# A change to a kernel

A Trainium2 kernel in Tile. Each change is traced through the code before it is run; then its result is given, and at the end why.

## The inputs

The reference program's inputs, by name, type and shape:

~~~text
L0_attn_x: float32 [2, 2048, 256]
L0_attn_lambdas: float32 [6, 1, 1, 256]
L0_attn_k_A: float32 [256, 64]
L0_attn_k_B: float32 [64, 256]
L0_attn_g_A: float32 [256, 128]
L0_attn_g_B: float32 [128, 256]
L0_attn_w_A: float32 [256, 64]
L0_attn_w_B: float32 [64, 256]
L0_attn_w_miu: float32 [1, 1, 256]
L0_attn_a_A: float32 [256, 64]
L0_attn_a_B: float32 [64, 256]
L0_attn_a_time: float32 [1, 1, 256]
L0_attn_x_A: float32 [256, 192]
L0_attn_x_B: float32 [6, 32, 256]
L0_attn_x_miu: float32 [1, 1, 256]
L0_attn_x_time: float32 [4, 64]
L0_attn_gn_gamma: float32 [256]
L0_attn_gn_beta: float32 [256]
L0_attn_rW: float32 [256, 256]
L0_attn_kW: float32 [256, 256]
L0_attn_vW: float32 [256, 256]
L0_attn_oW: float32 [256, 256]
L0_ffn_wi: float32 [1024, 256]
L0_ffn_bi: float32 [1024]
L0_ffn_wo: float32 [256, 1024]
L0_ffn_bo: float32 [256]
L0_ffn_lora_A: float32 [8, 16, 256]
L0_ffn_lora_B: float32 [8, 1024, 16]
L0_ffn_gate_w: float32 [8, 256]
L0_ffn_gate_b: float32 [8]
~~~

## The kernel

This version passes the check below.

~~~python
import math
from contextlib import ExitStack
import concourse.bass as bass
import concourse.tile as tile
from concourse import mybir
from concourse.masks import make_identity
from concourse._compat import with_exitstack
F32 = mybir.dt.float32
U8 = mybir.dt.uint8
AF = mybir.ActivationFunctionType
ALU = mybir.AluOpType
AX = mybir.AxisListType
P = 128
B, T, C = 2, 2048, 256
H, HS = 4, 64
DFF, E, R = 1024, 8, 16
L = 64
SUP = 256
NK = SUP // (B * L)
NCH = SUP // L
LEVELS = [1, 2, 4, 8, 16, 32]
LMAX = LEVELS[-1]
LN_EPS = 1e-5
GN_EPS = 1e-5 * H
DW = 66
LOG_TINY = -87.3365
CV = {"lam": 0, "x_miu": 6, "w_miu": 7, "a_time": 8, "x_time": 9}
@with_exitstack
def timemix_gated_by_lora_experts(ctx: ExitStack, tc: tile.TileContext, a: dict, out: bass.AP):
    nc = tc.nc
    PS = bass.MemoryType.PSUM
    const = ctx.enter_context(tc.tile_pool(name="const", bufs=1))
    wp = ctx.enter_context(tc.tile_pool(name="weights", bufs=1))
    hold = ctx.enter_context(tc.tile_pool(name="hold", bufs=1))
    sb2 = ctx.enter_context(tc.tile_pool(name="sb2", bufs=2))
    sb1 = ctx.enter_context(tc.tile_pool(name="sb1", bufs=1))
    ps_f = ctx.enter_context(tc.tile_pool(name="ps_f", bufs=4, space=PS))
    ps_inv = ctx.enter_context(tc.tile_pool(name="ps_inv", bufs=1, space=PS))
    ps_ch = ctx.enter_context(tc.tile_pool(name="ps_ch", bufs=1, space=PS))
    def psf(name):
        return ps_f.tile([P, 512], F32, tag="f", name=name)
    def t512(tag, name, bufs=None):
        return sb2.tile([P, 2, SUP], F32, tag=tag, name=name, bufs=bufs)
    ctx.enter_context(tc.manual_schedule(engines={mybir.EngineType.PE}))
    columns = [0]
    def matmul(out, lhsT, rhs, **kw):
        n = math.prod(rhs.shape[1:])
        side_by_side = (2 if lhsT.shape[0] <= 64 else 1) * (2 if lhsT.shape[1] <= 64 else 1)
        columns[0] += max(n, lhsT.shape[1]) // side_by_side
        nc.tensor.matmul(out, lhsT, rhs, **kw)
    def transpose(out, in_):
        columns[0] += P // 2
        nc.tensor.transpose(out, in_, ident)
    xin = a["x"].rearrange("(b n k p) c -> b n p k c", b=B, k=NK, p=L)
    xout = out.rearrange("b (n k p) c -> b n p k c", k=NK, p=L)
    NBLK = B * T // SUP
    xs_t = {}
    def half(b):
        return slice(L * b, L * b + L)
    def load_x(i):
        if i < NBLK and i not in xs_t:
            t = sb2.tile([P, NK, C], F32, tag="x", name=f"x{i}", bufs=4)
            for b in range(B):
                nc.sync.dma_start(out=t[half(b)], in_=xin[b, i])
            xs_t[i] = t
    load_x(0)
    cvec = const.tile([P, 2, 10], F32, name="cvec")
    nc.sync.dma_start(out=cvec, in_=a["cvec"].rearrange("(m p) j -> p m j", p=P))
    gateb = const.tile([P, E], F32, name="gateb")
    nc.sync.dma_start(out=gateb, in_=a["gate_b"].partition_broadcast(P))
    def weight(name, rows=P):
        src = a[name]
        k, n = src.shape[0] // rows, src.shape[1]
        t = wp.tile([rows, k, n], F32, name=f"w_{name}")
        nc.sync.dma_start(out=t, in_=src.rearrange("(k p) n -> p k n", p=rows))
        return t
    xA = weight("x_A")
    xB = weight("x_B", 96)
    lgT = weight("lgT")
    wkA = weight("wkA")
    wkB = weight("wkB")
    rWT = weight("rWT")
    kWT = weight("kWT")
    wiT = weight("wiT")
    lBT = weight("lBT")
    load_x(1)
    aA = weight("a_A")
    aB = wp.tile([P, C], F32, name="w_a_B")
    for b in range(2):
        nc.sync.dma_start(out=aB[half(b)], in_=a["a_B"])
    gA = weight("g_A")
    vWT = weight("vWT")
    gB = weight("g_B")
    woT = weight("woT")
    oWT = weight("oWT")
    biT = const.tile([P, DFF // P], F32, name="biT")
    nc.sync.dma_start(out=biT, in_=a["bi"].rearrange("(k p) -> p k", p=P), allow_slow_non_contiguous=True)
    gamma = const.tile([P, C], F32, name="gamma")
    nc.sync.dma_start(out=gamma, in_=a["gn_gamma"].partition_broadcast(P))
    beta = const.tile([P, C], F32, name="beta")
    nc.sync.dma_start(out=beta, in_=a["gn_beta"].partition_broadcast(P))
    bo2 = const.tile([P, C], F32, name="bo2")
    nc.sync.dma_start(out=bo2, in_=a["bo"].partition_broadcast(P))
    nc.vector.tensor_scalar(bo2, bo2, 2.0, None, ALU.mult)
    ident = const.tile([P, P], F32, name="ident")
    make_identity(nc, ident)
    eye = const.tile([P, L], F32, name="eye")
    for b in range(B):
        nc.vector.tensor_copy(eye[half(b)], ident[half(b), half(b)])
    ones = const.tile([P, P], F32, name="ones")
    nc.gpsimd.memset(ones, 1.0)
    lower = const.tile([P, E, E], F32, name="lower")
    nc.gpsimd.memset(lower, 1.0)
    nc.gpsimd.affine_select(out=lower, in_=lower, compare_op=ALU.is_gt, fill=0.0, base=0,
                            pattern=[[1, E], [-1, E]], channel_multiplier=0)
    mask = const.tile([P, len(LEVELS), LMAX], U8, name="mask")
    maskT = const.tile([P, len(LEVELS), LMAX], U8, name="maskT")
    def constants():
        yield "F"
        for t in STbuf:
            nc.gpsimd.memset(t, 0.0)
        for t in Dbuf + M1buf:
            nc.vector.memset(t, 0.0)
            yield "F"
        for m, second in ((mask, 0), (maskT, 1)):
            mf = hold.tile([P, len(LEVELS) * LMAX], F32, name=f"mf{second}")
            nc.gpsimd.memset(mf, 1.0)
            for li, h in enumerate(LEVELS):
                n, lo = LMAX // h, second * h
                for b in range(B):
                    mv = mf[half(b), li * LMAX : (li + 1) * LMAX].rearrange("p (n h) -> p n h", h=h)
                    nc.gpsimd.affine_select(out=mv, in_=mv, compare_op=ALU.is_ge, fill=0.0, base=-lo,
                                            pattern=[[-2 * h, n], [0, h]], channel_multiplier=1)
                    nc.gpsimd.affine_select(out=mv, in_=mv, compare_op=ALU.is_ge, fill=0.0, base=lo + h - 1,
                                            pattern=[[2 * h, n], [0, h]], channel_multiplier=-1)
                if li % 2:
                    yield "F"
            nc.vector.tensor_copy(m, mf.rearrange("p (l c) -> p l c", c=LMAX))
        yield None
    def mask_of(m, li, h, k):
        n = LMAX // h
        v = m[:, li, :].rearrange("p (n h) -> p n h", h=h)
        return v.unsqueeze(1).broadcast_to([P, k, n, h])
    def runs(ap, h, which):
        d = len(ap.shape)
        if d == 2:
            return ap.rearrange("p (n w h) -> p n w h", w=2, h=h)[:, :, which, :]
        return ap.rearrange("p m (n w h) -> p m n w h", w=2, h=h)[:, :, :, which, :]
    xtsel = const.tile([P, 2, H], F32, name="xtsel")
    nc.gpsimd.memset(xtsel, 0.0)
    for c in range(2):
        for par in range(2):
            rows = slice(64 * par, 64 * par + 64)
            nc.vector.tensor_copy(xtsel[rows, c, 2 * c + par : 2 * c + par + 1],
                                  cvec[rows, c, CV["x_time"] : CV["x_time"] + 1])
    def cv(name, c, j=0):
        k = CV[name] + j
        return cvec[:, c, k : k + 1]
    Dbuf = [hold.tile([P, 2, 8 * NK, DW], F32, name=f"D{j}") for j in range(2)]
    M1buf = [hold.tile([P, NK * H, L], F32, name=f"M1_{j}") for j in range(2)]
    STbuf = [hold.tile([P, 2, B, L], F32, name=f"ST_{j}") for j in range(2)]
    first = hold.tile([P, 2, NCH, L], F32, name="first")
    nc.gpsimd.memset(first, 0.0)
    xT_last = [first]
    data = {}
    state = [0]
    count = {"M1": 0}
    def take(bufs, kind):
        count[kind] += 1
        return bufs[count[kind] % len(bufs)]
    def normed(i):
        q = data[i] = {}
        load_x(i + 1)
        xt = q["x"] = xs_t.pop(i)
        st = sb1.tile([P, NK, 6], F32, tag="bst", name=f"bst{i}")
        mv = sb1.tile([P, NK, 2], F32, tag="bmv", name=f"bmv{i}")
        for k in range(NK):
            nc.vector.bn_stats(st[:, k, :], xt[:, k, :])
            nc.vector.bn_aggr(mv[:, k, :], st[:, k, :])
        rstd = sb1.tile([P, NK], F32, tag="rstd", name=f"rstd{i}")
        nc.vector.tensor_scalar(rstd, mv[:, :, 1], LN_EPS, None, ALU.add)
        nc.scalar.activation(rstd, rstd, AF.Sqrt)
        nc.vector.reciprocal(rstd, rstd)
        xn = q["xn"] = sb1.tile([P, 2, SUP], F32, tag="xn", name=f"xn{i}")
        for k in range(NK):
            nc.vector.tensor_scalar(xn[:, k, :], xt[:, k, :], mv[:, k, 0:1], rstd[:, k : k + 1],
                                    ALU.subtract, ALU.mult)
    def turned(i):
        q = data[i]
        xTp = psf(f"xTp{i}").rearrange("p (c t) -> p c t", c=2)
        for c in range(2):
            for k in range(NK):
                transpose(xTp[:, c, k * P : (k + 1) * P], q["xn"][:, k, c * P : (c + 1) * P])
        xT = q["xT"] = sb2.tile([P, 2, SUP], F32, tag="xT", name=f"xT{i}", bufs=3)
        nc.scalar.copy(xT, xTp)
        dx = q["dx"] = sb1.tile([P, 2, SUP], F32, tag="dx", name=f"dx{i}")
        xj = xT.rearrange("p c (j t) -> p c j t", t=L)
        dj = dx.rearrange("p c (j t) -> p c j t", t=L)
        xm_, dm = xT.rearrange("p c (j t) -> p (c j) t", t=L), dx.rearrange("p c (j t) -> p (c j) t", t=L)
        nc.gpsimd.tensor_sub(dm[:, :, 1:], xm_[:, :, 0 : L - 1], xm_[:, :, 1:])
        nc.gpsimd.tensor_sub(dj[:, :, B:, 0:1], xj[:, :, 0 : NCH - B, L - 1 : L], xj[:, :, B:, 0:1])
        before = xT_last[0]
        nc.gpsimd.tensor_sub(dj[:, :, 0:B, 0:1], before[:, :, NCH - B :, L - 1 : L], xj[:, :, 0:B, 0:1])
        xT_last[0] = xj
        xm = q["xm"] = sb1.tile([P, 2, SUP], F32, tag="xm", name=f"xm{i}")
        for c in range(2):
            nc.vector.scalar_tensor_tensor(xm[:, c, :], dx[:, c, :], cv("x_miu", c), xT[:, c, :],
                                           ALU.mult, ALU.add)
    def front(i):
        yield "F"
        if i == 0:
            normed(0)
            turned(0)
        q = data[i]
        xT, xm, dx = q["xT"], q["xm"], q["dx"]
        lgp = psf(f"lgp{i}")[:, : NK * (P + E)].rearrange("p (k r) -> p k r", k=NK)
        for k in range(NK):
            for c in range(2):
                matmul(lgp[:, k, :], xT[:, c, k * P : (k + 1) * P], lgT[:, c, :], start=(c == 0), stop=(c == 1))
        lg = sb1.tile([P, NK, E], F32, tag="lg", name=f"lg{i}")
        nc.vector.tensor_tensor(lg, lgp[:, :, P:], gateb.unsqueeze(1).broadcast_to([P, NK, E]), ALU.add)
        low = q["low"] = sb2.tile([P, NK, P], F32, tag="low", name=f"low{i}")
        nc.scalar.copy(low, lgp[:, :, 0:P])
        yield "F"
        mixp = psf(f"mixp{i}").rearrange("p (m t) -> p m t", m=2)
        for m in range(2):
            for c in range(2):
                matmul(mixp[:96, m, :], xA[:, c, m * 96 : (m + 1) * 96], xm[:, c, :],
                       start=(c == 0), stop=(c == 1))
        mix = sb1.tile([96, 2, SUP], F32, tag="mix", name=f"mix{i}")
        nc.scalar.activation(mix, mixp[:96], AF.Tanh)
        mx = sb1.tile([P, NK], F32, tag="mx", name=f"mx{i}")
        nc.vector.tensor_reduce(mx, lg, AX.X, ALU.max)
        for k in range(NK):
            nc.vector.tensor_scalar(lg[:, k, :], lg[:, k, :], mx[:, k : k + 1], LOG_TINY,
                                    ALU.subtract, ALU.max)
        ex = sb1.tile([P, NK, E], F32, tag="ex", name=f"ex{i}")
        nc.scalar.activation(ex, lg, AF.Exp)
        gt = sb1.tile([P, NK, E, E], F32, tag="gt", name=f"gt{i}")
        ge = sb1.tile([P, NK, E, E], F32, tag="ge", name=f"ge{i}")
        other = lg.unsqueeze(2).broadcast_to([P, NK, E, E])
        own = lg.unsqueeze(3).broadcast_to([P, NK, E, E])
        nc.vector.tensor_tensor(gt, other, own, ALU.is_gt)
        nc.vector.tensor_tensor(ge, other, own, ALU.is_ge)
        nc.vector.tensor_tensor(ge, ge, lower.unsqueeze(1).broadcast_to([P, NK, E, E]), ALU.mult)
        nc.vector.tensor_tensor(gt, gt, ge, ALU.max)
        rank = sb1.tile([P, NK, E], F32, tag="rank", name=f"rank{i}")
        nc.vector.tensor_reduce(rank, gt, AX.X, ALU.add)
        oh = q["oh"] = sb2.tile([P, NK, 2, E], F32, tag="oh", name=f"oh{i}")
        for s in range(2):
            nc.vector.tensor_scalar(oh[:, :, s, :], rank, float(s), None, ALU.is_equal)
        den = sb1.tile([P, NK], F32, tag="den", name=f"den{i}")
        nc.vector.tensor_reduce(den, ex, AX.X, ALU.add)
        nc.vector.reciprocal(den, den)
        nc.vector.scalar_tensor_tensor(ex, rank, 2.0, ex, ALU.is_lt, ALU.mult)
        vsum = q["vsum"] = sb2.tile([P, NK], F32, tag="vsum", name=f"vsum{i}")
        nc.vector.tensor_reduce(vsum, ex, AX.X, ALU.add)
        nc.vector.tensor_tensor(vsum, vsum, den, ALU.mult)
        def mixed(*groups):
            mp = [psf(f"miu{i}_{g}").rearrange("p (c t) -> p c t", c=2) for g in groups]
            for c in range(2):
                for g, p in zip(groups, mp):
                    r0, m = 32 * (g % 3), g // 3
                    matmul(p[:, c, :], xB[r0 : r0 + 32, m, c * P : (c + 1) * P], mix[r0 : r0 + 32, m, :],
                           start=True, stop=True)
            xds = []
            for g, p in zip(groups, mp):
                xd = t512("ta", f"xd{i}_{g}", 6)
                for c in range(2):
                    nc.vector.scalar_tensor_tensor(xd[:, c, :], p[:, c, :], cv("lam", c, g), dx[:, c, :],
                                                   ALU.add, ALU.mult)
                nc.gpsimd.tensor_add(xd, xd, xT)
                xds.append(xd)
            return xds
        def project(w, src, name):
            p = psf(name).rearrange("p (c t) -> p c t", c=2)
            for co in range(2):
                for c in range(2):
                    matmul(p[:, co, :], w[:, c, co * P : (co + 1) * P], src[:, c, :],
                           start=(c == 0), stop=(c == 1))
            return p
        AR = q["AR"] = sb2.tile([P, 2, 516], F32, tag="AR", name=f"AR{i}", bufs=3)
        BK = q["BK"] = sb2.tile([P, 2, 2 * SUP], F32, tag="BK", name=f"BK{i}", bufs=3)
        rv = AR[:, 1, 1:513].rearrange("p (c t) -> p c t", c=2)
        av = AR[:, 0, 0:512].rearrange("p (c t) -> p c t", c=2)
        bv = BK[:, 0, :].rearrange("p (c t) -> p c t", c=2)
        kv = BK[:, 1, :].rearrange("p (c t) -> p c t", c=2)
        yield "M"
        xw, xk = mixed(1, 2)
        yield "M"
        xr, xa = mixed(0, 4)
        yield "F"
        wkp = psf(f"wkp{i}")[:, :SUP]
        for c in range(2):
            for j, src in ((0, xw), (1, xk)):
                matmul(wkp[half(j), :], wkA[:, c, half(j)], src[:, c, :], start=(c == 0), stop=(c == 1))
        wk = sb1.tile([P, SUP], F32, tag="wk", name=f"wk{i}")
        nc.scalar.activation(wk, wkp, AF.Tanh)
        aap = psf(f"aap{i}")[:, :P]
        for c in range(2):
            for j in range(2):
                matmul(aap[half(j), :], aA[:, c, :], xa[:, c, j * P : (j + 1) * P], start=(c == 0), stop=(c == 1))
        aa = sb1.tile([P, P], F32, tag="aa", name=f"aa{i}")
        nc.scalar.copy(aa, aap)
        yield "F"
        nc.scalar.copy(rv, project(rWT, xr, f"rp{i}"))
        yield "F"
        kp = ps_ch.tile([P, 2, 512], F32, tag="ch", name=f"kp{i}")
        for co in range(2):
            for c in range(2):
                matmul(kp[:, co, 0:SUP], kWT[:, c, co * P : (co + 1) * P], xk[:, c, :], start=(c == 0), stop=False)
        zp = psf(f"zp{i}").rearrange("p (c t) -> p c t", c=2)
        for co in range(2):
            for dst, j in ((zp[:, co, :], 0), (kp[:, co, 0:SUP], 1)):
                matmul(dst, wkB[half(j), 0, co * P : (co + 1) * P], wk[half(j), :], start=(j == 0), stop=True)
        agp = [psf(f"agp{i}")[:, 0 : 2 * P].rearrange("p (c t) -> p c t", c=2), kp[:, :, SUP : SUP + P]]
        for co in range(2):
            for j in range(2):
                matmul(agp[j][:, co, :], aB[half(j), co * P : (co + 1) * P], aa[half(j), :], start=True, stop=True)
        kp = kp[:, :, 0:SUP]
        kraw = sb1.tile([P, 2, SUP], F32, tag="kraw", name=f"kraw{i}")
        nc.scalar.copy(kraw, kp)
        ksq = sb1.tile([P, 2, SUP], F32, tag="ksq", name=f"ksq{i}")
        nc.scalar.activation(ksq, kp, AF.Square)
        dec = q["dec"] = sb2.tile([P, 2 * SUP], F32, tag="dec", name=f"dec{i}")
        dec3 = dec.rearrange("p (c t) -> p c t", c=2)
        for co in range(2):
            nc.scalar.activation(dec3[:, co, :], zp[:, co, :], AF.Sigmoid, bias=cv("w_miu", co))
        ag = sb1.tile([P, 2, SUP], F32, tag="ag", name=f"ag{i}")
        for co in range(2):
            for j in range(2):
                nc.scalar.activation(ag[:, co, j * P : (j + 1) * P], agp[j][:, co, :], AF.Sigmoid,
                                     bias=cv("a_time", co))
        nc.gpsimd.tensor_add(ksq[:, 0, :], ksq[:, 0, :], ksq[:, 1, :])
        nc.vector.tensor_scalar(dec, dec, 2.0**-114, math.exp(-0.5), ALU.max, ALU.mult)
        yield "M"
        xg, xv = mixed(5, 3)
        yield "F"
        ssp = psf(f"ssp{i}")[:, :SUP]
        matmul(ssp, ones, ksq[:, 0, :], start=True, stop=True)
        rn = sb1.tile([P, SUP], F32, tag="rn", name=f"rn{i}")
        nc.vector.tensor_scalar(rn, ssp, 1e-24, None, ALU.max)
        nc.vector.reciprocal(rn, rn)
        yield "F"
        ggp = psf(f"ggp{i}")[:, :SUP]
        for c in range(2):
            matmul(ggp, gA[:, c, :], xg[:, c, :], start=(c == 0), stop=(c == 1))
        gg = q["gg"] = sb2.tile([P, SUP], F32, tag="gg", name=f"gg{i}", bufs=3)
        nc.scalar.activation(gg, ggp, AF.Tanh)
        nc.scalar.activation(rn, rn, AF.Sqrt)
        sq = t512("ta", f"sq{i}", 6)
        nc.scalar.activation(sq, dec3, AF.Sqrt)
        kn = t512("ta", f"kn{i}", 6)
        nc.gpsimd.tensor_mul(kn, kraw, rn.unsqueeze(1).broadcast_to([P, 2, SUP]))
        nc.scalar.mul(av, kn, -1.0)
        nc.vector.scalar_tensor_tensor(bv, ag, 2.0, kn, ALU.mult, ALU.mult)
        nc.gpsimd.tensor_mul(kv, kn, sq)
        yield "F"
        vp = psf(f"vp{i}").rearrange("p (k c) -> p k c", k=NK)
        for k in range(NK):
            for c in range(2):
                matmul(vp[:, k, :], xv[:, c, k * P : (k + 1) * P], vWT[:, c, :],
                       start=(c == 0), stop=(c == 1))
        V = q["V"] = sb2.tile([P, NK, C], F32, tag="V", name=f"V{i}", bufs=3)
        nc.scalar.copy(V, vp)
        rk = t512("ta", f"rk{i}", 6)
        nc.gpsimd.tensor_mul(rk, kn, rv)
        if i + 1 < NBLK:
            normed(i + 1)
            yield "F"
            turned(i + 1)
        yield "F"
        bop = psf(f"bop{i}")[:, : NK * H].rearrange("p (k h) -> p k h", h=H)
        for k in range(NK):
            for c in range(2):
                matmul(bop[:, k, :], rk[:, c, k * P : (k + 1) * P], xtsel[:, c, :],
                       start=(c == 0), stop=(c == 1))
        bon = q["bon"] = sb2.tile([P, NK * H], F32, tag="bon", name=f"bon{i}", bufs=3)
        nc.vector.tensor_copy(bon, bop.rearrange("p k h -> p (k h)"))
        yield None
    def levels(i):
        q = data[i]
        AR, BK = q["AR"], q["BK"]
        D = q["D"] = Dbuf[i % 2]
        X = sb1.tile([P, NK * H, L], F32, tag="X", name=f"X{i}")
        Z = q["Z"] = sb2.tile([P, NK * H, L], F32, tag="Z", name=f"Z{i}")
        def blocks():
            for k in range(NK):
                for pair in range(2):
                    for b in range(B):
                        for par in range(2):
                            yield k, pair, b, par, half(par), ((pair * NK + k) * B + b) * L
        def products(li, h):
            levp = [psf(f"lev{i}_{h}_{par}").rearrange("p (m q n h) -> p m q n h", m=4 * NK, q=2, h=h)
                    for par in range(2)]
            for key in range(2):
                for k, pair, b, par, rows, c0 in blocks():
                    matmul(levp[par][half(b), (k * 2 + pair) * 2 + key], BK[rows, key, c0 : c0 + L],
                           runs(AR[rows, :, c0 : c0 + L], h, 1), start=True, stop=True)
            for par in range(2):
                nc.vector.copy_predicated(
                    runs(D[:, par, :, 0:L], h, 1), mask_of(mask, li, h, 8 * NK),
                    levp[par].rearrange("p m q n h -> p (m q) n h"))
        def last_queries():
            lp = [psf(f"last{i}_{par}")[:, 0 : 4 * NK].unsqueeze(2) for par in range(2)]
            for key in range(2):
                for k, pair, b, par, rows, c0 in blocks():
                    matmul(lp[par][half(b), (k * 2 + pair) * 2 + key, :], BK[rows, key, c0 : c0 + L],
                           AR[rows, 1, c0 + L : c0 + L + 1], start=True, stop=True)
            for par in range(2):
                nc.vector.tensor_copy(
                    D[:, par].rearrange("p (m q) v -> p m q v", q=2)[:, :, 1, L : L + 1], lp[par])
        def decay_on(h):
            np_ = SUP // h
            bpv = q["bp"].rearrange("p (n w) -> p n w", w=2)
            first = bpv[:, :, 0:1].unsqueeze(1).broadcast_to([P, 2, np_, h])
            second = bpv[:, :, 1:2].unsqueeze(1).broadcast_to([P, 2, np_, h])
            ka = runs(BK, h, 0)
            nc.gpsimd.tensor_mul(ka, ka, second)
            qa = runs(AR[:, :, 0 : 2 * SUP], h, 1)
            nc.vector.tensor_tensor(qa, qa, first, ALU.mult)
            nbp = sb2.tile([P, np_], F32, tag=f"bp{2 * h}", name=f"bp{i}_{2 * h}", bufs=3 if h == LMAX else 1)
            nc.gpsimd.tensor_mul(nbp, bpv[:, :, 0], bpv[:, :, 1])
            q["bp"] = nbp
        def each():
            for e in range(H):
                for k in range(NK):
                    for b in range(B):
                        yield e, k, b, k * H + e
        def inv_tile(name):
            t = ps_inv.tile([P, NK, 512], F32, tag="inv", name=name).rearrange("p k (e v) -> p (k e) v", e=H)
            return t[:, :, 0:LMAX], t[:, :, LMAX : LMAX + L]
        def by_run(t, h):
            return t.rearrange("p m (n h) -> p m n h", h=h)
        def first_inverse():
            nt = ps_inv.tile([P, 2, 512], F32, tag="inv", name=f"n{i}")[:, :, 0 : NK * 2 * LMAX]
            nt = nt.rearrange("p z (m n) -> p z m n", n=LMAX)
            for k, pair, b, par, rows, c0 in blocks():
                matmul(nt[half(b), par, k * 2 + pair, :], AR[rows, 0, c0 : c0 + L],
                       runs(BK[rows, 0, c0 : c0 + L], 1, 0).squeeze(2), start=True, stop=True)
            for par in range(2):
                xv = X.rearrange("p (m z) (n w) -> p z m n w", z=2, w=2)[:, par, :, :, 0]
                nc.vector.copy_predicated(xv, maskT[:, 0, :].unsqueeze(1).broadcast_to([P, NK * 2, LMAX]),
                                          nt[:, par])
        def transposed(zt):
            for e, k, b, m in each():
                matmul(zt[half(b ^ k), m], X[half(b), m, :], eye[half(b)], start=True, stop=True)
        def inverse1(li, h, m1):
            m1 = by_run(m1, h)
            for e, k, b, m in each():
                matmul(m1[half(b ^ k), m], D[half(b), e % 2, (k * 2 + e // 2) * 4, 0:L],
                       runs(X[half(b), m, :], h, 0), start=True, stop=True)
        def inverse2(li, h, xp):
            xp, M1 = by_run(xp, h), q["M1"]
            for e, k, b, m in each():
                matmul(xp[half(b), m], Z[half(b ^ k), m, :], runs(M1[half(b ^ k), m, :], h, 0),
                       start=True, stop=True)
            nc.vector.copy_predicated(runs(X, h, 0), mask_of(maskT, li, h, NK * H), xp)
        def last_inverse(li, h, zp):
            zp, M1 = by_run(zp, h), q["M1"]
            for e, k, b, m in each():
                matmul(zp[half(b), m], M1[half(b), m, :], runs(Z[half(b), m, :], h, 1),
                       start=True, stop=True)
            nc.vector.copy_predicated(runs(Z, h, 1), mask_of(mask, li, h, NK * H), zp)
        q["bp"] = q["dec"]
        nc.gpsimd.tensor_copy(X, eye.unsqueeze(1).broadcast_to([P, NK * H, L]))
        yield "T"
        products(0, 1)
        first_inverse()
        decay_on(1)
        yield "T"
        products(1, 2)
        decay_on(2)
        zt = inv_tile(f"zt{i}_1")[1]
        transposed(zt)
        nc.scalar.copy(Z, zt)
        for li, h in list(enumerate(LEVELS))[1:]:
            yield "T"
            m1, zt = inv_tile(f"m1p{i}_{h}")
            inverse1(li, h, m1)
            if h > 2:
                transposed(zt)
            M1 = q["M1"] = take(M1buf, "M1")
            nc.scalar.copy(runs(M1, h, 0), by_run(m1, h))
            if h > 2:
                nc.scalar.copy(Z, zt)
            yield "T"
            if h < LMAX:
                products(li + 1, 2 * h)
                decay_on(2 * h)
                inverse2(li, h, inv_tile(f"x{i}_{h}")[0])
            else:
                last_queries()
                lastr = AR[:, 1, 1:513].rearrange("p (m t) -> p m t", t=L)[:, :, L - 1 : L]
                nc.vector.tensor_tensor(lastr, lastr, q["bp"].unsqueeze(2), ALU.mult)
                last_inverse(li, h, inv_tile(f"z{i}_{h}")[0])
        yield None
    def chunks(i):
        q = data[i]
        AR, BK, V, xt = q["AR"], q["BK"], q["V"], q["x"]
        D, Z = q["D"], q["Z"]
        bpk = q["bp"].rearrange("p (a k b) -> p a k b", a=2, k=NK)
        Y = sb1.tile([P, NK, C], F32, tag="Y", name=f"Y{i}")
        YS = t512("tc", f"YS{i}")
        BT = [None] * NK
        def of_head(ap, e):
            return ap[:, e * L : (e + 1) * L]
        def pair_matrix(k, b, par, pair, key, query):
            return D[half(b), par, ((k * 2 + pair) * 2 + key) * 2 + query, query : query + L]
        def ch_tile(name):
            return ps_ch.tile([P, 2, 512], F32, tag="ch", name=name)
        def by_pair(ap):
            return ap.rearrange("p z (a j) -> p z a j", a=2)
        def like(ap):
            return ap.rearrange("p (a z j) -> p z a j", a=2, z=2)
        def keys_by_token(k):
            BTp = psf(f"BTp{i}_{k}").rearrange("p (a y s) -> p a y s", a=2, y=2)
            for pair in range(2):
                c0 = (pair * NK + k) * B * L
                for key in range(2):
                    transpose(BTp[:, pair, key, :], BK[:, key, c0 : c0 + P])
            BT[k] = sb2.tile([P, 2, 2, P], F32, tag="BT", name=f"BT{i}_{k}")
            nc.scalar.copy(BT[k], BTp)
        yield "T"
        rvp = ch_tile(f"rvp{i}")[:, :, 0:C]
        for k in range(NK):
            for e in range(H):
                for b in range(B):
                    matmul(of_head(rvp[half(b ^ k), k], e), pair_matrix(k, b, e % 2, e // 2, 1, 0),
                           of_head(V[half(b), k, :], e), start=True, stop=True)
        RV = sb1.tile([P, NK, C], F32, tag="RV", name=f"RV{i}")
        nc.scalar.copy(RV, rvp)
        for k in range(NK):
            S = STbuf[state[0] % 2]
            Sn = STbuf[(state[0] + 1) % 2]
            state[0] += 1
            yield "T"
            sa = ch_tile(f"sa{i}_{k}")
            for query, flip in ((0, k), (1, 0)):
                dst = by_pair(sa[:, :, query * P : (query + 1) * P])
                for pair in range(2):
                    for b in range(B):
                        for par in range(2):
                            c0 = ((pair * NK + k) * B + b) * L + query
                            matmul(dst[half(b ^ flip), par, pair, :], AR[half(par), query, c0 : c0 + L],
                                   S[half(par), pair, b, :], start=True, stop=True)
            rhs = sb1.tile([P, C], F32, tag="rhs", name=f"rhs{i}_{k}")
            nc.vector.tensor_tensor(like(rhs), by_pair(sa[:, :, 0:P]), like(RV[:, k, :]), ALU.add)
            nc.scalar.copy(like(YS[:, k, :]), by_pair(sa[:, :, P : 2 * P]))
            yield "N"
            keys_by_token(k)
            yield "T"
            up = ch_tile(f"up{i}_{k}")[:, 0, 0:C]
            for e in range(H):
                for b in range(B):
                    matmul(of_head(up[half(b)], e), Z[half(b ^ k), k * H + e, :], of_head(rhs[half(b ^ k)], e),
                           start=True, stop=True)
            U = sb1.tile([P, C], F32, tag="U", name=f"U{i}_{k}")
            nc.scalar.copy(U, up)
            Sd = sb1.tile([P, 2, B, L], F32, tag="Sd", name=f"Sd{i}_{k}")
            nc.gpsimd.tensor_mul(Sd, S, bpk[:, :, k, :].unsqueeze(3).broadcast_to([P, 2, B, L]))
            yield "T"
            uv = ch_tile(f"uv{i}_{k}")
            sp = by_pair(uv[:, :, 0:P])
            for pair in range(2):
                for key, val in ((1, V[:, k, :]), (0, U)):
                    for par in range(2):
                        for b in range(B):
                            matmul(sp[half(par), b, pair, :], BT[k][half(b), pair, key, half(par)],
                                   of_head(val[half(b)], 2 * pair + par), start=(key == 1), stop=(key == 0))
            yp = uv[:, :, P : P + C]
            for e in range(H):
                for key, val in ((1, V[:, k, :]), (0, U)):
                    for b in range(B):
                        matmul(of_head(yp[half(b), b], e), pair_matrix(k, b, e % 2, e // 2, key, 1),
                               of_head(val[half(b)], e), start=(key == 1), stop=(key == 0))
            nc.vector.tensor_tensor(Sn.rearrange("p a b j -> p b a j"), sp, Sd.rearrange("p a b j -> p b a j"), ALU.add)
            for b in range(B):
                nc.scalar.copy(Y[half(b), k, :], yp[half(b), b])
        yield 6
        KH = NK * H
        def heads(t):
            return t.rearrange("p k (h j) -> p (k h) j", j=HS)
        def per_head(t):
            return t.unsqueeze(2).broadcast_to([P, KH, HS])
        nc.gpsimd.tensor_add(Y, Y, YS)
        gmean = sb1.tile([P, KH], F32, tag="gmean", name=f"gmean{i}")
        nc.vector.tensor_reduce(gmean, heads(Y), AX.X, ALU.add)
        nc.vector.tensor_scalar(gmean, gmean, 1.0 / HS, None, ALU.mult)
        nc.vector.tensor_tensor(heads(Y), heads(Y), per_head(gmean), ALU.subtract)
        ysq = t512("tc", f"ysq{i}")
        nc.scalar.activation(ysq, Y, AF.Square)
        yield 7
        gvar = sb1.tile([P, KH], F32, tag="gvar", name=f"gvar{i}")
        nc.vector.tensor_reduce(gvar, heads(ysq), AX.X, ALU.add)
        nc.vector.tensor_scalar(gvar, gvar, 1.0 / HS, GN_EPS, ALU.mult, ALU.add)
        nc.scalar.activation(gvar, gvar, AF.Sqrt)
        nc.vector.reciprocal(gvar, gvar)
        nc.vector.tensor_tensor(heads(Y), heads(Y), per_head(gvar), ALU.mult)
        nc.gpsimd.tensor_mul(Y, Y, gamma.unsqueeze(1).broadcast_to([P, NK, C]))
        nc.gpsimd.tensor_add(Y, Y, beta.unsqueeze(1).broadcast_to([P, NK, C]))
        bonv = t512("tc", f"bonv{i}")
        nc.gpsimd.tensor_mul(heads(bonv), heads(V), per_head(q["bon"]))
        nc.gpsimd.tensor_add(Y, Y, bonv)
        yield 8
        gp = psf(f"gp{i}").rearrange("p (k c) -> p k c", k=NK)
        for k in range(NK):
            matmul(gp[:, k, :], q["gg"][:, k * P : (k + 1) * P], gB[:, 0, :], start=True, stop=True)
        nc.vector.tensor_tensor(Y, Y, gp, ALU.mult)
        yield 9
        ygp = psf(f"ygp{i}").rearrange("p (c t) -> p c t", c=2)
        for c in range(2):
            for k in range(NK):
                transpose(ygp[:, c, k * P : (k + 1) * P], Y[:, k, c * P : (c + 1) * P])
        yg = t512("tc", f"yg{i}")
        nc.scalar.copy(yg, ygp)
        yield 10
        finish_experts(i)
        op = psf(f"op{i}").rearrange("p (k c) -> p k c", k=NK)
        for k in range(NK):
            for c in range(2):
                matmul(op[:, k, :], yg[:, c, k * P : (k + 1) * P], oWT[:, c, :],
                       start=(c == 0), stop=(c == 1))
        gate = q["gate"]
        nc.vector.tensor_tensor(gate, op, gate, ALU.mult)
        nc.gpsimd.tensor_add(xt, xt, gate)
        for b in range(B):
            nc.sync.dma_start(out=xout[b, i], in_=xt[half(b)])
        del data[i]
        yield None
    def experts(i):
        yield "F"
        q = data[i]
        xT, oh, vsum = q["xT"], q["oh"], q["vsum"]
        la = t512("tf", f"la{i}").rearrange("p k (s r) -> p k s r", s=2)
        for s in range(2):
            (nc.vector, nc.gpsimd)[s].tensor_tensor(
                la[:, :, s, :].rearrange("p k (e r) -> p k e r", r=R),
                q["low"].rearrange("p k (e r) -> p k e r", r=R),
                oh[:, :, s, :].unsqueeze(3).broadcast_to([P, NK, E, R]), ALU.mult)
        yield "F"
        latp = psf(f"latp{i}").rearrange("p (s t) -> p s t", s=2)
        for s in range(2):
            for k in range(NK):
                transpose(latp[:, s, k * P : (k + 1) * P], la[:, k, s, :])
        lat = t512("tf", f"lat{i}")
        nc.scalar.copy(lat, latp)
        yield "F"
        hT = sb1.tile([P, DFF // P, SUP], F32, tag="hT", name=f"hT{i}")
        for f in range(DFF // P):
            fc = slice(f * P, (f + 1) * P)
            basep = psf(f"basep{i}_{f}")[:, :SUP]
            for c in range(2):
                matmul(basep, wiT[:, c, fc], xT[:, c, :], start=(c == 0), stop=(c == 1))
            base = sb2.tile([P, SUP], F32, tag="base", name=f"base{i}_{f}")
            nc.scalar.activation(base, basep, AF.Identity, bias=biT[:, f : f + 1])
            yield "F"
            lop = psf(f"lop{i}_{f}").rearrange("p (s t) -> p s t", s=2)
            matmul(lop, lBT[:, 0, fc], lat, start=True, stop=True)
            hs = sb2.tile([P, 2, SUP], F32, tag="hs", name=f"hs{i}_{f}")
            nc.vector.tensor_tensor(hs, lop, base.unsqueeze(1).broadcast_to([P, 2, SUP]), ALU.add)
            nc.scalar.activation(hs, hs, AF.Relu)
            nc.gpsimd.tensor_add(hT[:, f, :], hs[:, 0, :], hs[:, 1, :])
            yield "F"
        gate = q["gate"] = t512("gate", f"gate{i}", 3)
        for k in range(NK):
            fop = psf(f"fop{i}_{k}")[:, :C]
            for f in range(DFF // P):
                matmul(fop, hT[:, f, k * P : (k + 1) * P], woT[:, f, :],
                       start=(f == 0), stop=(f == DFF // P - 1))
            nc.vector.tensor_tensor(gate[:, k, :], fop, bo2, ALU.add)
            yield "F"
        sg = t512("tf", f"sg{i}")
        for k in range(NK):
            nc.scalar.activation(sg[:, k, :], gate[:, k, :], AF.Sigmoid, scale=vsum[:, k : k + 1])
            nc.vector.scalar_tensor_tensor(gate[:, k, :], gate[:, k, :], vsum[:, k : k + 1], sg[:, k, :],
                                           ALU.mult, ALU.mult)
        yield None
    class Part:
        def __init__(self, gen, total):
            self.gen, self.total, self.done = gen, total, 0
            self.kind = next(gen)
        def step(self):
            before = columns[0]
            self.kind = next(self.gen)
            self.done += columns[0] - before
        def live(self):
            return self.kind is not None
        def progress(self):
            return self.done / self.total
    FRONT, EXPERTS, OTHER, TURNS = 8992, 12544, 2304, 12
    ex = [0, None]
    def experts_at():
        return ex[0] + (min(ex[1].progress(), 0.999) if ex[1] else 0.0)
    def experts_step():
        if ex[1] is None:
            ex[1] = Part(experts(ex[0]), EXPERTS)
        ex[1].step()
        if not ex[1].live():
            ex[:] = ex[0] + 1, None
    def experts_ready():
        return ex[0] < NBLK and "vsum" in data.get(ex[0], {})
    def finish_experts(i):
        while ex[0] <= i:
            experts_step()
    def experts_due(w, frac):
        if w < 0:
            return 0.8 * max(0.0, (frac - 0.3) / 0.7)
        return min(NBLK, 0.8 + 0.92 * (w + frac) if w < NBLK else 0.8 + 0.92 * NBLK + frac)
    for w in range(-1, NBLK + 1):
        lv = Part(levels(w), 1) if 0 <= w < NBLK else None
        ch = Part(chunks(w - 1), OTHER) if 0 <= w - 1 else None
        fr = Part(front(w + 1), FRONT) if w + 1 < NBLK else None
        co = Part(constants(), 1) if w < 0 else None
        start = experts_due(w, 0.0)
        share = max(experts_due(w, 1.0) - start, 1e-6)
        total = (FRONT if fr else 0) + share * EXPERTS + (OTHER if ch else 0)
        spent = 0
        for j in range(TURNS):
            for p in (lv, ch):
                if p and p.kind == "T":
                    p.step()
            before = columns[0]
            if fr and fr.kind == "M":
                fr.step()
            while ch and (ch.kind == "N" or isinstance(ch.kind, int) and ch.kind <= j):
                ch.step()
            if co and co.live():
                co.step()
            end, frac = total * (j + 1) / TURNS, (j + 1) / TURNS
            while spent + columns[0] - before < end or j == TURNS - 1:
                ahead = []
                if fr and (fr.kind == "F" or fr.kind == "M" and j == TURNS - 1):
                    ahead.append((fr.progress(), 0, fr.step))
                if experts_ready() and (experts_at() < experts_due(w, frac) - 1e-3 or ahead and j < TURNS - 1):
                    ahead.append(((experts_at() - start) / share, 1, experts_step))
                if not ahead:
                    break
                min(ahead, key=lambda a: a[:2])[2]()
            spent += columns[0] - before
        while ch and ch.live():
            ch.step()
        while co and co.live():
            co.step()
        assert not any(p and p.live() for p in (lv, ch, fr, co))
def kernel(**inputs):
    import numpy as np
    import concourse.bacc as bacc
    from concourse.bass_utils import run_bass_kernel_spmd
    g = {k[3:]: np.asarray(v) for k, v in inputs.items()}
    at = {k[5:]: v for k, v in g.items() if k.startswith("attn_")}
    ff = {k[4:]: v for k, v in g.items() if k.startswith("ffn_")}
    flat = {
        "x": at["x"].reshape(B * T, C),
        "cvec": np.stack([*at["lambdas"].reshape(6, C), at["x_miu"].reshape(C), at["w_miu"].reshape(C),
                          at["a_time"].reshape(C), at["x_time"].reshape(C)], axis=1),
        "x_A": at["x_A"],
        "x_B": at["x_B"].reshape(192, C),
        "rWT": at["rW"].T, "kWT": at["kW"].T, "vWT": at["vW"].T, "oWT": at["oW"].T,
        "wkA": np.concatenate([at["w_A"], at["k_A"]], axis=1),
        "wkB": np.concatenate([at["w_B"], at["k_B"]], axis=0),
        "a_A": at["a_A"], "a_B": at["a_B"], "g_A": at["g_A"], "g_B": at["g_B"],
        "gn_gamma": at["gn_gamma"], "gn_beta": at["gn_beta"],
        "lgT": np.concatenate([ff["lora_A"].reshape(E * R, C), ff["gate_w"]], axis=0).T, "gate_b": ff["gate_b"],
        "lBT": ff["lora_B"].transpose(0, 2, 1).reshape(E * R, DFF),
        "wiT": ff["wi"].T, "bi": ff["bi"], "woT": ff["wo"].T, "bo": ff["bo"],
    }
    nc = bacc.Bacc("TRN2", target_bir_lowering=False, num_devices=1)
    arrays, args = {}, {}
    for name, v in flat.items():
        v = np.ascontiguousarray(v)
        arrays[f"in_{name}"] = v
        args[name] = nc.dram_tensor(f"in_{name}", v.shape, mybir.dt.from_np(v.dtype), kind="ExternalInput").ap()
    out = nc.dram_tensor("out_0", (B, T, C), F32, kind="ExternalOutput").ap()
    with tile.TileContext(nc) as tc:
        timemix_gated_by_lora_experts(tc, args, out)
    r = run_bass_kernel_spmd(nc, [arrays], core_ids=[0])
    return r.results[0]["out_0"]
~~~

## The check

Each version is built for the chip and then run in the instruction-level simulator with its race detector on. The run must end, and the outputs must be finite and agree with the reference within bounds. A version can fail by a data race, a semaphore race, a deadlock, NaN or inf, wrong values, a read of memory that it has not written, or a refusal by the build. The simulator fills memory that was never written with NaN and refuses most reads of bytes that still belong to an earlier tile. Tile gives a tile its slot at its first write; tiles of one tag take their slots in the order in which the code first writes them, while other ready work may be reordered; a deadlock over slots is found when the kernel is built.

## Change 1, to the kernel above

~~~diff
--- before.py
+++ after.py
@@ -41,7 +41,7 @@
         return ps_f.tile([P, 512], F32, tag="f", name=name)
     def t512(tag, name, bufs=None):
         return sb2.tile([P, 2, SUP], F32, tag=tag, name=name, bufs=bufs)
-    ctx.enter_context(tc.manual_schedule(engines={mybir.EngineType.PE}))
+    ctx.enter_context(tc.manual_schedule(engines={mybir.EngineType.PE, mybir.EngineType.DVE, mybir.EngineType.Activation}))
     columns = [0]
     def matmul(out, lhsT, rhs, **kw):
         n = math.prod(rhs.shape[1:])
~~~

### Trace

1. There is one hunk: `manual_schedule(engines={mybir.EngineType.PE})` gains `DVE` and `Activation`. No operand, shape, bank, tag or size changes. What changes is that VectorE and ScalarE instructions now stay in the order in which the code writes them, as TensorE's did. GpSimd and the sync DMAs remain free to be reordered.

2. Data dependencies point backward in code order, so a fixed order alone cannot break them. The risk is slots. If that older tile has an access later in code order on the same fixed engine, the two wait on each other. Which tags cross the interleaved generators? They are `x`, `xT`, `low`, `oh`, `vsum`, `AR`, `BK`, `V`, `gg`, `bon`, `gate`, `dec` and `Z`.

3. `x`, bufs=4: window w traces `load_x(w+3)` inside `normed(w+2)`, while `chunks(w-1)` still needs x(w-1) until `nc.gpsimd.tensor_add(xt, xt, gate)` and its DMA out. The load is on sync, which is not fixed, and its first DVE reader is `normed(w+3)` in the next window. No cycle forms here through VectorE.

4. `low` and `oh`, bufs=2: front(w+1) writes them, reusing the slots of w-1, which are read in the `la` step of experts(w-1). At the start of window w the experts stand near 0.8+0.92w. For w=14 that is 13.68, so experts(13) is past its `la` step. `xT` with 3 buffers is rewritten late in window w, when experts(w-1) is past its `wiT` products. These close.

5. `vsum`, bufs=2, is different: it is read at the very end of experts, by `nc.scalar.activation(sg[:, k, :], ..., scale=vsum[:, k : k + 1])` and by a `nc.vector.scalar_tensor_tensor` that takes `vsum[:, k : k + 1]`. It is written in the second work step of front by `nc.vector.tensor_reduce(vsum, ex, AX.X, ALU.add)`. Can front(w+1) reach that write before experts(w-1) has run its last step?

6. Expert columns: `latp` 256, then 8 × (512+512)=8192, then two `fop` groups of 2048; the total is 12544, the constant. Before the first `fop`, progress is 8448/12544=0.673; after it 0.837; after the second 1.0, capped to 0.999. The `sg` step comes after another `yield "F"`, so it is a separate step.

7. Early trip, w=1: start is 1.72, so experts(0) finished long before vsum(2). Middle trip, w=9: start is 9.08, and experts(8) is done. At w=10 start is 10.0; a pending 9.999 gives a negative fraction, so the expert step is chosen before front.

8. End of w=10: `experts_due(10, 1.0)` = 0.8+0.92·11 = 10.92. At 10.837 the test `experts_at() < ... - 1e-3` allows the second `fop`, giving 10.999. Another step needs a value below 10.919, or to win the `min` against front; its key would be (10.999-10.0)/0.92=1.086, above any front progress. So the `sg` step of experts(10) stays pending.

9. w=11, j=0: start=10.92, and the expert key is 0.079/0.92=0.086. Front(12) has progress 0 and wins; `lgp` adds 4·136=544 columns. Its progress is now 544/8992=0.0605, still below 0.086, and 544 is below the turn's end (about 1903), so front wins again. That step writes vsum(12). `finish_experts(10)` is only reached in chunks at turn 10.

10. vsum(12) needs the slot of vsum(10), since vsum(11) holds the other. vsum(10) is released after the `scalar_tensor_tensor` of experts(10), which is written later on VectorE. With VectorE fixed, the `tensor_reduce` stands ahead of the instruction that would free its slot: a cycle on one engine. Before the change the scheduler could let that later VectorE work pass, and the `sg` step holds no matmul, so TensorE's order did not forbid it.

11. Space and operands are untouched, and semaphores are still generated. The certain fault is the slot cycle on tag `vsum` at window 11, found when the kernel is built. The forecast is a deadlock, provided the fixed order is strict.

Verdict before the run: it deadlocks (chance of passing: 5 in 100).

### Result

The version deadlocked.

~~~text
DeadlockException: Deadlock detected!
Tile X12_13406 (needed by I-13408, InstTensorCopy from kernel.py::466) is waiting for a slot of tag 'X' of pool 'sb1' (bufs=1); all of that tag's slots are held by X11_12308.
Tile x14_13304 (needed by I-13305, InstDMACopy from kernel.py::64) is waiting for a slot of tag 'x' of pool 'sb2' (bufs=4); all of that tag's slots are held by x10_8893, x11_9976, x12_11173, x13_12206.
Tile vsum12_12428 (needed by I-12429, InstTensorReduce from kernel.py::257) is waiting for a slot of tag 'vsum' of pool 'sb2' (bufs=2); all of that tag's slots are held by vsum10_10264, vsum11_11351.
Tile BTp10_0_12525 (needed by I-12526, InstMatmult from kernel.py::53) is waiting for a slot of tag 'f' of pool 'ps_f' (bufs=4); all of that tag's slots are held by lev11_2_0_12433, lev11_2_1_12434, miu12_1_12511, miu12_2_12512.
If the tiles on a line above must be live at the same time, raise bufs= for their tag or give some of them another tag.
  line 775, in kernel: with tile.TileContext(nc) as tc:
~~~

## Trying a fix

Steps 8 to 10 found this fault: the message's vsum12, needed by the InstTensorReduce, waits while vsum10 and vsum11 hold both slots of tag 'vsum' (bufs=2). A third slot lets vsum12 take the one left by vsum9, whose expert has finished, while VectorE and ScalarE stay in code order.

~~~diff
--- before.py
+++ after.py
@@ -254,5 +254,5 @@
         nc.vector.reciprocal(den, den)
         nc.vector.scalar_tensor_tensor(ex, rank, 2.0, ex, ALU.is_lt, ALU.mult)
-        vsum = q["vsum"] = sb2.tile([P, NK], F32, tag="vsum", name=f"vsum{i}")
+        vsum = q["vsum"] = sb2.tile([P, NK], F32, tag="vsum", name=f"vsum{i}", bufs=3)
         nc.vector.tensor_reduce(vsum, ex, AX.X, ALU.add)
         nc.vector.tensor_tensor(vsum, vsum, den, ALU.mult)
~~~

In window w front(w+1) then waits for vsum(w-2), and the experts start at 0.8+0.92w, above w-1 in every window, so its readers are written earlier. low and oh hold at w=14 (13.68), xT at w=13 (12.76), and the PSUM tiles are consumed within their steps. The third slot adds two fp32 values per partition before padding. The remaining risk is a different cycle under three fixed orders. Chance of passing: 90 in 100.

The patched version passed the check.

The run confirms that three slots on tag `vsum` suffice with PE, DVE and Activation all fixed, and no second deadlock shows; it was not made on a chip. The patch cures the fault and keeps the whole change, at the price of one more small slot. One number in the forecast is too broad: "the experts start at 0.8+0.92w" fails at w=-1, where `experts_due` starts at 0; the conclusion still holds. No other place needs mending.

## Why change 1 failed

The deciding rule, from the code and the message: an instruction on an engine in fixed order must not wait for a slot that can be freed only after later work on that same engine. Here the waiting `tensor_reduce` and the freeing `scalar_tensor_tensor` are both on VectorE.

In the passing kernel only PE was fixed, so VectorE could run the pending `sg` work first, and that step holds no matmul.

On a chip. The build stops while the instructions are being ordered, so no program exists and nothing reaches a chip.

The trace in hindsight. Steps 8 to 10 decided it and hold. Step 2's list is incomplete: it leaves out tag `bp64`, which `levels` writes and `chunks` reads; its three buffers keep it out of this fault, since `levels(w)` reuses the slot of w-3, whose last reader in `chunks(w-3)` is written in window w-2. The list also leaves out the PSUM tags `f` and `ch`, whose slots the generators share; their tiles are consumed within the step that writes them, and the `BTp10_0` line of the message is a consequence of the stopped VectorE.

Step 11's proviso about a strict order is settled by the message. Step 3 found no cycle of its own on `x`, and the patched version bears that out: it passes with `bufs=4` there, so the `x14` line was a consequence. Step 2 lists `AR`, `BK`, `V`, `gg`, `bon`, `gate`, `dec` and `Z`, and no later step tests them; the patched version passes with their buffers unchanged. The trace named no second fault, and none appeared.

To carry over. When an engine is added to `manual_schedule`, run the interleaving through every window in which a lagging generator may still hold an old tile, and for each tag written or read on that engine check whether every access freeing the reused slot is written before the new tile's first write. Where one is written later, there is a cycle if it stands, or something it waits for stands, behind an instruction in fixed order that waits for the new tile; a later access that depends on no such work is harmless.
